# A change to a kernel

A Trainium2 kernel in raw Bass. Each change is traced through the code before it is run; then its result is given, and at the end why.

## The inputs

From the reference program:

~~~python
kernel_name = 'mk_cond_resid_d4_seqx_r8_2f5918'
~~~

The reference program's inputs, by name, type and shape:

~~~text
x: float32 [32, 32, 256]
itok_Bx257_0_4111: int32 [32, 257]
itok_B_37_3939: int32 [32]
itok_B_1_198: int32 [32]
itok_B_0_7: int32 [32]
fside_8xS_0: float32 [8, 32]
L0_cond_Wq: float32 [256, 256]
L0_cond_Wk: float32 [128, 256]
L0_cond_Wv: float32 [128, 256]
L0_cond_Wo: float32 [256, 256]
L0_cond_q_norm_scale: float32 [32]
L0_cond_k_norm_scale: float32 [32]
L0_cond_k_blocks: float32 [4112, 4, 16, 32]
L0_cond_v_blocks: float32 [4112, 4, 16, 32]
L1_cond_weights: float32 [200, 32, 32]
L2_cond_weights: float32 [8, 32, 32]
L3_cond_Wg: float32 [256, 1024]
L3_cond_Wu: float32 [256, 1024]
L3_cond_Wd: float32 [1024, 256]
L3_cond_Ag: float32 [8, 256, 16]
L3_cond_Bg: float32 [8, 16, 1024]
L3_cond_Au: float32 [8, 256, 16]
L3_cond_Bu: float32 [8, 16, 1024]
L3_cond_Ad: float32 [8, 1024, 16]
L3_cond_Bd: float32 [8, 16, 256]
~~~

## The kernel

This version passes the check below. Parts that the changes do not touch are left out, as marked.

~~~python
from contextlib import ExitStack
import concourse.bass as bass
import numpy as np
from concourse import mybir
F32 = mybir.dt.float32
F16 = mybir.dt.float16
F32R = mybir.dt.float32r
I32 = mybir.dt.int32
ALU = mybir.AluOpType
ACT = mybir.ActivationFunctionType
AX = mybir.AxisListType
P = 128
B, T, D = 32, 32, 256
H, G, HD = 8, 4, 32
GS = H // G
HALF = HD // 2
BLOCK, WINDOW = 16, 128
NBLK = 257
CACHE_BLOCKS = 16 * NBLK
GB = P // T
NG = B // GB
NPAIR = NG // 2
KD = D // P
SPAN = WINDOW + T
SLOTS = 12
BT = 8
NT = B // BT
BP = BT * SLOTS
# ... lines 29 to 31 left out
KV = 2 * G * HD
BELEMS = G * BLOCK * HD
OLD_ROWS = B * SLOTS * BLOCK
NEW_ROWS = B * T
TILE_ROWS = BP * BLOCK
# ... lines 37 to 40 left out
SCALE = 256.0 ** -0.5
EPS = 1e-6
THETA = 10000.0
BIG = 2.0 ** 100
TWO_PI = 2.0 * np.pi
# ... lines 46 to 52 stand in the diff
        where[name] = (at, at + n)
        at += n
    return where, at
C128, C128_N = layout([("ident", P), ("hide", SPAN), ("posbig", SPAN), ("pair", 2), ("sample", GB),
                       ("tok", 1), ("adapter", 1), ("freq", HALF)])
C96, C96_N = layout([("slot", 1), ("table", NT), ("own", NT * BLOCK), ("writer", BT * WS), ("off", BLOCK),
                     ("wslot", 1), ("wrow", 1)])
C32, C32_N = layout([("tok_b", P), ("blk_b", BP), ("wrt_b", NW), ("of_len", NG + NT + 1 + B), ("group", GB * NG)])
def tables():
    p = np.arange(P)
    a = np.zeros((P, C128_N), np.float32)
    def put(arr, where, name, v):
        lo, hi = where[name]
        arr[:, lo:hi] = v
    i = np.arange(SPAN)[None, :]
    t = (p % T)[:, None]
    put(a, C128, "ident", np.eye(P))
# ... lines 70 to 79 left out
    tile = np.arange(NT)[None, :]
# ... lines 81 to 95 left out
    put(c, C32, "of_len", np.concatenate([s // GB == np.arange(NG)[None, :], s // BT == np.arange(NT)[None, :],
                                          np.ones((B, 1)), np.eye(B)], axis=1))
    g = np.arange(GB * NG)[None, :]
    put(c, C32, "group", s == (g % NG) * GB + g // NG)
# ... lines 100 to 115 left out
FIRST_ORDER = (
    [("use", "a"), "lora", ("shift", 1), "adapt", ("place", 1), ("now", 0), ("spread", 0), ("use", "b"),
     ("use", "gu0"), "gate0", "up0", "gate1",
     "up1", "gate2", "up2", ("split", "ad"), ("kt", 0), "gate3", ("scores", 0), ("den", 0), "up3", ("fetch", 1), ("spread", 1),
     ("use", "gu1"), "gate4", "up4", "gate5", ("split", "d"), ("pt0", 0), "up5", ("pt1", 0), "gate6", "up6", ("pv", 0),
     ("split", "bd"), ("wo", 0), "gate7", ("mix1", 0), "up7", ("mix2", 0), ("ahead", 0), ("use", "d"), "down00",
     ("xt", 0), "down01", ("kt", 1), ("xf", 0), ("scores", 1), ("den", 1), "down10", ("use", "ad"), "down_lora0", ("pt0", 1),
# ... lines 123 to 130 stand in the diff
    with ctx:
        def sb(name, shape, dt=F32):
            return ctx.enter_context(nc.sbuf_tensor(name, shape, dt))
        def share(*layers):
            sizes, made = [], []
            for layer in layers:
                with ExitStack() as inner:
                    made.append([inner.enter_context(nc.sbuf_tensor(name, shape, dt)) for name, shape, dt in layer])
                sizes.append(sum(-(-int(np.prod(shape[1:])) * (2 if dt == F16 else 4) // 32) * 8
                                 for _, shape, dt in layer))
            sb(f"place_of_{layers[0][0][0]}", [P, max(sizes)])
            return made
        def sem(name):
            return ctx.enter_context(nc.semaphore(name))
        kv_rows = nc.dram_tensor("kv_rows", (OLD_ROWS + NEW_ROWS, KV), F32, kind="Internal").ap()
        row_table = nc.dram_tensor("row_table", (B, SLOTS * BLOCK), F32, kind="Internal").ap()
        mix_rows = nc.dram_tensor("mix_rows", (2, B, T * T), F32, kind="Internal").ap()
# ... lines 148 to 152 left out
        def c1(name):
            return k128[:, C128[name][0]:C128[name][1]]
        def c9(name):
            return k96[:, C96[name][0]:C96[name][1]]
# ... lines 157 to 167 stand in the diff
        (wo_raw,), (a_high,) = share([("wo_raw", [P, 2, GS, G * HD], F32)],
                                     [("a_high", [P, 2 * KD * NR], F32R)])
        w_o = sb("w_o", [P, GS, D])
        (early,), (gu_high,) = share([("early", [P, 2 * BELEMS], F32)],
                                     [("gu_high", [P, 2 * KD, FF], F32R)])
        (angle, turn, rest, sincos), (moved,), (d_high, b_high) = share(
            [("angle", [P, NG, HALF], F32), ("turn", [P, 2, NG, HALF], F32), ("rest", [P, 2, NG, HALF], F32),
             ("sincos", [P, 2, NG, HALF], F32)],
            [("moved", [P, BLOCK * KV], F32)],
            [("d_high", [P, NF * D], F32R), ("b_high", [NR, 2 * FF], F32R)])
        (rope_c, rope_s), (ad_high,) = share(
            [("rope_c", [P, 2, NG, HD], F32), ("rope_s", [P, 2, NG, HD], F32)],
            [("ad_high", [P, NF * NR], F32R)])
        (a_raw,), (a_low,) = share([("a_raw", [P, 2 * KD * NR], F32)], [("a_low", [P, 2 * KD * NR], F32R)])
        (d_raw,), (d_low,) = share([("d_raw", [P, NF * D], F32)], [("d_low", [P, NF * D], F32R)])
        (bd_raw,), (bd_low,) = share([("bd_raw", [NR, D], F32)], [("bd_low", [NR, D], F32R)])
        bd_high = sb("bd_high", [NR, D], F32R)
        lower, upper = slice(0, FF // 2), slice(FF // 2, FF)
        WEIGHTS = {"a": (a_raw[:, :], a_high[:, :], a_low[:, :]), "b": (b_raw[:, :], b_high[:, :], b_low[:, :]),
                   "gu0": (gu_raw[:, :, lower], gu_high[:, :, lower], gu_low[:, :, lower]),
                   "gu1": (gu_raw[:, :, upper], gu_high[:, :, upper], gu_low[:, :, upper]),
                   "ad": (ad_raw[:, :], ad_high[:, :], ad_low[:, :]), "d": (d_raw[:, :], d_high[:, :], d_low[:, :]),
# ... lines 190 to 203 left out
        len_sel = sb("len_sel", [B, NG + NT + 1 + B])
        ad_sel = sb("ad_sel", [B, B])
        len_all = sb("len_all", [P, 80])
        adapt = sb("adapt", [NR, B])
        thresh = sb("thresh", [P, B])
# ... lines 209 to 218 stand in the diff
        slot_i = sb("slot_i", [BP, NT], I32)
        slot_f = sb("slot_f", [BP, NT])
        tidx = sb("tidx", [BP, NT], I32)
        blk_i = sb("blk_i", [BP, NT], I32)
        blk_f = sb("blk_f", [BP, NT])
# ... lines 224 to 231 left out
        (wr_diag, wr_all), (th0, th1, th2, gs0, gs1, lowd_high) = share(
# ... lines 233 to 235 left out
        wid_sel = sb("wid_sel", [BP, NT, BT * WS])
# ... lines 237 to 239 left out
        winner = sb("winner", [BP, NT * BLOCK])
        won = sb("won", [BP, NT * BLOCK])
        rows = sb("rows", [BP, NT * BLOCK])
# ... lines 243 to 247 left out
        near_i = sb("near_i", [P, NG + 1], I32)
        (mix_raw,), (h_low,) = share([("mix_raw", [B, 2, T * T], F32)], [("h_low", [P, NF, PAIR_TOK], F32R)])
        mix_w = sb("mix_w", [P, 2, NG, T])
        side_b = sb("side_b", [B, T])
        bias = sb("bias", [P, NG])
        R = range(2)
# ... lines 254 to 270 stand in the diff
        x2 = [sb(f"x2_{r}", [P, D]) for r in R]
        x3 = [sb(f"x3_{r}", [P, D]) for r in R]
        x3_t = sb("x3_t", [P, KD, 2, P])
        xf_high = sb("xf_high", [P, KD * PAIR_TOK], F32R)
        xf_low = sb("xf_low", [P, KD * PAIR_TOK], F32R)
        (low_raw,), (low_low,) = share([("low_raw", [NR, 2 * PAIR_TOK], F32)],
                                       [("low_low", [NR, 2 * PAIR_TOK], F32R)])
        low_high = sb("low_high", [NR, 2 * PAIR_TOK], F32R)
        (lowd_raw,), (lowd_low,) = share([("lowd_raw", [NR, PAIR_TOK], F32)], [("lowd_low", [NR, PAIR_TOK], F32R)])
        th, gs = (th0, th1, th2), (gs0, gs1)
        hf = [sb(f"hf{r}", [P, PAIR_TOK]) for r in R]
# ... lines 282 to 285 left out
        bank = [ctx.enter_context(nc.psum_tensor(f"bank{n}", [P, 512], F32)) for n in range(8)]
# ... lines 287 to 303 left out
        k_in = sem("k_in")
        v_in = sem("v_in")
        k_moved = sem("k_moved")
        v_moved = sem("v_moved")
        blk_out = sem("blk_out")
        new_out = sem("new_out")
# ... lines 310 to 313 left out
        arg_ready = sem("arg_ready")
        sin_ready = sem("sin_ready")
        rope_ready = sem("rope_ready")
        vk_psum = sem("vk_psum")
        vk_ready = sem("vk_ready")
        q_psum = sem("q_psum")
        q_ready = sem("q_ready")
        sq_ready = sem("sq_ready")
        ssum_ready = sem("ssum_ready")
        meansq_ready = sem("meansq_ready")
        rms_ready = sem("rms_ready")
        cos_ready = sem("cos_ready")
        job_done = sem("job_done")
        qt_psum = sem("qt_psum")
        qt_ready = sem("qt_ready")
# ... lines 329 to 345 left out
        kv_in = [sem(f"kv_in{r}") for r in R]
# ... lines 347 to 395 left out
        def over(ap, axis, n):
            ap = ap.unsqueeze(axis)
            shape = list(ap.shape)
            shape[axis] = n
            return ap.broadcast_to(shape)
        LOW_BANKS, HIGH_BANKS = bank[0:4], bank[4:8]
        FFN_BANKS = bank[4:8]
        SCORE = slice(0, 2 * SPAN)
        block = ctx.enter_context(nc.Block())
        def blocks_of(table, t0, t1):
            v = table.rearrange("(t b) (j o) -> (b j) t o", t=NT, o=BLOCK)[:, t0:t1, :]
# ... lines 407 to 411 left out
        def _(sp):
            sp.dma_start(len_i[:, :], lens.rearrange("(b o) -> b o", o=1)).then_inc(small_in, 16)
            sp.dma_start(k32[:, :], c32).then_inc(small_in, 16)
            sp.dma_start(k96[:, :], c96).then_inc(small_in, 16)
            sp.dma_start(k128[:, :], c128).then_inc(k128_in, 16)
            sp.dma_start(xs[:, :, :], x.rearrange("(g s) t d -> (s t) g d", s=GB)).then_inc(x_in, 16)
            sp.dma_start(wv_raw[:, :], Wv).then_inc(wvkq_in, 16)
            sp.dma_start(wk_raw[:, :], Wk).then_inc(wvkq_in, 16)
            sp.dma_start(wq_raw[:, :, :], Wq.rearrange("(a p) d -> p a d", p=P)).then_inc(wvkq_in, 16)
            for a in range(2):
                for h in range(GS):
# ... lines 423 to 434 stand in the diff
                lo = t * TILE_ROWS + (NEW_ROWS if t else 0)
                sp.dma_start(kv_rows[lo:lo + TILE_ROWS, :].rearrange("(p o) c -> p (o c)", o=BLOCK),
                             kv_blk[:, :, :].rearrange("p o c -> p (o c)")).then_inc(blk_out, 16)
            def rows_out_to_table(t0, t1):
                sp.wait_ge(rows_ready, 1 if t0 == 0 else 2)
                sp.dma_start(blocks_of(row_table, t0, t1), blocks_of_rows(t0, t1)).then_inc(rows_out, 16)
            def rows_back(t1):
# ... lines 442 to 451 stand in the diff
                for k in range(KD):
                    at = (a * KD + k) * NR
                    sp.dma_start(a_raw[:, at:at + NR].rearrange("p (n r) -> p n r", r=RANK),
                                 src[:, k * P:(k + 1) * P, :].rearrange("n p r -> p n r")).then_inc(w_in["a"], 16)
# ... lines 456 to 462 stand in the diff
                sp.dma_start(gu_raw[:, a * KD:(a + 1) * KD, :], src.rearrange("(k p) f -> p k f", p=P)
                             ).then_inc(w_in["gu"], 16)
            block_rows(3)
            rows_out_to_table(1, NT)
            sp.dma_start(d_raw[:, :].rearrange("p (k d) -> p k d", k=NF), Wd.rearrange("(k p) f -> p k f", p=P)
                         ).then_inc(w_in["d"], 16)
            rows_back(NT)
            for k in range(NF):
                sp.dma_start(ad_raw[:, k * NR:(k + 1) * NR].rearrange("p (n r) -> p n r", r=RANK),
                             Ad[:, k * P:(k + 1) * P, :].rearrange("n p r -> p n r")).then_inc(w_in["ad"], 16)
            sp.dma_start(bd_raw[:, :], Bd.rearrange("n r f -> (n r) f")).then_inc(w_in["bd"], 16)
            def store(m):
                for r in R:
                    sp.wait_ge(y_ready, 2 * m + r + 1)
                    sp.dma_start(out[bass.ds(m * 2 * GB + GB * r, GB), :, :].rearrange("s t d -> (s t) d"),
                                 xs[:, bass.ds(2 * m + r, 1), :].rearrange("p a d -> p (a d)")).then_inc(y_out, 16)
            with sp.Fori(0, NPAIR) as m:
                store(m)
            sp.wait_ge(y_out, 16 * NG)
# ... lines 482 to 488 left out
        def _(pool):
# ... lines 490 to 492 left out
            for t in range(NT):
# ... lines 494 to 496 left out
            pool.wait_ge(blk_in, 16 * NT)
            def load_blocks(t):
                for dst, src, seen, done in ((k_raw, kb, k_moved, k_in), (v_raw, vb, v_moved, v_in)):
                    if t:
                        pool.wait_ge(seen, t)
# ... lines 502 to 518 stand in the diff
            pool.wait_ge(mix_idx_in, 32)
            for n, (w, i) in enumerate(((w1, cond_i), (w2, subj_i))):
                pool.indirect_dma_start(mix_raw[:, n, :], None, w.rearrange("n c d -> n (c d)"),
# ... lines 522 to 528 stand in the diff
            def prepare(n, r, pair):
                table_rows = kv_rows if pair is not None else kv_rows[0:TILE_ROWS + NEW_ROWS, :]
                if pair is not None:
                    pool.wait_ge(kv_in[r], pair * (GB + 1) * 16)
# ... lines 533 to 545 left out
            def spread_q(n, r):
                for h in range(GS):
                    src = q_t[:, bass.ds(n, 1), h, :].rearrange("p a (s t) -> p (a s) t", s=GB)
                    pool.tensor_tensor(q_bd[r][:, :, :, h, :], over(src, 2, 2),
                                       over(over(c1("pair"), 1, GB), 3, T), ALU.mult).then_inc(qbd_ready, 1)
            def spread_w(n, r):
                for w in range(2):
                    src = mix_w[:, w, bass.ds(n, 1), :].rearrange("p a d -> p (a d)")
                    pool.tensor_tensor(w_mix[r][:, w, :, :], over(src, 1, GB), over(c1("sample"), 2, T),
                                       ALU.mult).then_inc(wmix_ready, 1)
            def normalise(n, r):
                for half in range(2):
                    pool.wait_ge(rden_ready, 2 * n + half + 1)
                    s = slice(2 * half, 2 * half + 2)
                    v = prob[r][:, s, :, 0:P].rearrange("p s c i -> p (s c) i")
                    scale = rden[r][:, 4 * half:4 * half + 4]
                    pool.tensor_tensor(v, v, over(scale, 2, P), ALU.mult).then_inc(prob_ready, 1)
                    pool.tensor_tensor(prob_near[r][:, :, s, :].rearrange("p c s i -> p s c i"),
                                       prob[r][:, s, :, P:SPAN],
                                       over(scale.rearrange("p (s c) -> p s c", c=2), 3, T),
                                       ALU.mult).then_inc(prob_ready, 1)
            def keep(n, r):
                pool.wait_ge(x3_ready, n + 1)
                pool.tensor_copy(xs[:, bass.ds(n, 1), :].rearrange("p a d -> p (a d)"), x3[r][:, :]).then_inc(x3_kept, 1)
            pool.wait_ge(qt_ready, 1)
            for r in R:
# ... lines 572 to 578 stand in the diff
            def pair_steps(order, m):
                for step in order:
                    if step[0] == "load":
                        load_blocks(step[1])
                    elif step[0] == "split" and SPLITS[step[1]] == "pool":
                        take_low(pool, step[1])
                    elif step[0] == "place":
                        pool.wait_ge(place_ready, 5)
                        pool.wait_ge(blk_out, 16 * NT)
                        pool.wait_ge(qt_ready, NT)
# ... lines 589 to 602 left out
            for r in R:
# ... lines 604 to 606 left out
            with pool.Fori(1, NPAIR - 1) as m:
                pair_steps(LOOP_ORDER, m)
            pool.wait_ge(kv_in[0], (NPAIR + 1) * (GB + 1) * 16)
        @block.scalar
        def _(act):
# ... lines 612 to 615 left out
            for n in range(2):
                act.wait_ge(xt_psum, 2 * n + 1)
                act.copy(x_t[:, n, 0:4, :].rearrange("p g t -> p (g t)"), bank[1 + 2 * n][:, :]).then_inc(xt_ready, 1)
            act.wait_ge(w_psum, 1)
            act.copy(w_vkq[:, :, 0:KV], bank[5][:, :].rearrange("p (k c) -> p k c", k=KD)).then_inc(w_ready, 1)
            act.wait_ge(arg_ready, 1)
# ... lines 622 to 638 stand in the diff
                         ).then_inc(q_ready, 1)
            def move_k(t):
# ... lines 641 to 651 stand in the diff
                src = bank[1 + i][:, :].rearrange("p (t c) -> p t c", t=2)
                act.copy(new_kv[:, 2 * i:2 * i + 2, G * HD:KV], src[:, :, 0:G * HD])
# ... lines 654 to 695 stand in the diff
                    act.wait_ge(kt_psum, n + 1)
                    act.copy(k_t[r][:, :, 0:P], b[0][:, :].rearrange("p (s i) -> p s i", s=GB)).then_inc(far_kt_ready, 1)
                elif stage == "scores":
                    for half in range(2):
                        act.wait_ge(ntop_ready, 2 * n + half + 1)
                        for j in range(4 * half, 4 * half + 4):
                            v = prob[r][:, j // 2, j % 2, :]
# ... lines 703 to 705 left out
                elif stage == "pt0":
                    act.wait_ge(pfar_psum, 2 * n + 1)
                    act.copy(p_far[r][:, 0:2, :].rearrange("p s c -> p (s c)"), b[2][:, :]).then_inc(pfar0_ready, 1)
                elif stage == "pv":
                    act.wait_ge(o_psum, n + 1)
                    act.copy(o_t[r][:, :, :, :].rearrange("p h s t -> p s h t"),
                             b[1][:, 0:2 * P].rearrange("p (s h t) -> p s h t", s=GB, h=GS)).then_inc(o_ready, 1)
                elif stage == "xt":
# ... lines 714 to 716 left out
                    act.copy(x3_t[:, :, r, :], b[0][:, 0:2 * P].rearrange("p (k t) -> p k t", k=KD)
                             ).then_inc(x3t_ready, 1)
                elif stage == "xf":
                    act.wait_ge(x3t_ready, n + 1)
                    act.copy(xf_half(xf_high, r), x3_t[:, :, r, :]).then_inc(xfhigh_ready, 1)
            def take_high(name):
                act.wait_ge(w_in[name[0:2] if name in ("gu0", "gu1") else name], 16 * LOADS[name])
                if name in ("gu0", "gu1"):
                    act.wait_ge(v_moved, NT)
                    act.wait_ge(k_moved, NT)
                if name in ("b", "d"):
                    act.wait_ge(blk_out, 16 * NT)
                act.copy(WEIGHTS[name][1], WEIGHTS[name][0]).then_inc(high_ready, 1)
            def h_high_part(m, f):
                act.wait_ge(hf_ready, NF * m + f + 1)
                act.copy(h_high[:, f, :], hf[f % 2][:, :]).then_inc(hhigh_ready, 1)
            def ffn(piece, m):
                if piece == "adapt":
                    act.wait_ge(lowraw_ready, m + 1)
                    act.copy(low_high[:, :], low_raw[:, :]).then_inc(lowhigh_ready, 1)
# ... lines 737 to 745 left out
                elif piece == "down_lora1":
                    act.wait_ge(lowdraw_ready, m + 1)
                    act.copy(lowd_high[:, :], lowd_raw[:, :]).then_inc(lowdhigh_ready, 1)
# ... lines 749 to 767 left out
        def _(dve):
            count = [0]
            def then(ins):
                count[0] += 1
                ins.then_inc(vector_order, 1)
                dve.wait_ge(vector_order, count[0])
# ... lines 774 to 778 left out
            dve.tensor_scalar(ad_sel[:, :], c3("of_len")[:, NG + NT + 1:], subj_f[:, 0:1], None,
                              ALU.mult).then_inc(sel_ready, 1)
# ... lines 781 to 787 left out
            dve.scalar_tensor_tensor(tidx[:, :], slot_f[:, :], float(NBLK - 1), c9("table"), ALU.min,
                                     ALU.add).then_inc(tidx_ready, 1)
# ... lines 790 to 809 left out
            dve.tensor_copy(w_vkq[:, :, KV:], bank[6][:, :].rearrange("p (k c) -> p k c", k=KD)).then_inc(w_ready, 1)
            def writers():
# ... lines 812 to 815 left out
                then(dve.tensor_scalar(wr_d[:, :], c9("off"), wr_off[:, 0:1], None, ALU.add))
                then(dve.tensor_scalar(wr_e[:, :], wr_d[:, :], c9("wrow"), None, ALU.add))
                then(dve.scalar_tensor_tensor(wr_f[:, :], wr_d[:, :], 0.0, wr_e[:, :], ALU.is_ge, ALU.mult))
                then(dve.scalar_tensor_tensor(wr_e[:, :], wr_d[:, :], float(T - 1), wr_f[:, :], ALU.is_le, ALU.mult))
                dve.tensor_tensor(wr_diag[:, :, :], over(ident[0:BP, 0:NW], 1, BLOCK), over(wr_e[:, :], 2, NW),
                                  ALU.mult).then_inc(diag_ready, 1)
            def writer_blocks():
                dve.wait_ge(blk_in, 16 * NT)
                then(dve.tensor_copy(blk_f[:, :], blk_i[:, :]))
                dve.tensor_tensor(wid_sel[:, :, :], over(c9("writer"), 1, NT), over(blk_f[:, :], 2, BT * WS),
                                  ALU.mult).then_inc(widsel_ready, 1)
            def take_w_o():
                dve.wait_ge(w_psum, 3)
                dve.tensor_copy(w_o[:, :, :].rearrange("p h d -> p (h d)"), bank[7][:, :]).then_inc(w_ready, 1)
            def small_tables():
                then(dve.tensor_scalar(thresh[:, :], len_all[:, 16:16 + B], -BIG, BIG * WINDOW, ALU.mult, ALU.add))
# ... lines 832 to 836 left out
            def move_v(t):
                dve.wait_ge(v_in, 16 * (t + 1))
                if t:
                    dve.wait_ge(blk_out, 16 * t)
# ... lines 841 to 882 stand in the diff
                dve.wait_ge(job_done, j + 1)
            def find_winners(t):
                then(dve.tensor_scalar(same[:, :], wid_all[:, :], blk_f[:, t:t + 1], None, ALU.is_equal))
                then(dve.tensor_tensor(cand[:, :, :], wr_all[:, :, :], over(same[:, :], 1, BLOCK), ALU.mult))
                then(dve.tensor_reduce(winner[:, t * BLOCK:(t + 1) * BLOCK], cand[:, :, :], AX.X, ALU.max))
            def number_rows(t0, t1):
                c = slice(t0 * BLOCK, t1 * BLOCK)
                own = c9("own")[:, c]
                then(dve.tensor_scalar(won[:, c], winner[:, c], 0.0, None, ALU.is_gt))
                then(dve.scalar_tensor_tensor(winner[:, c], winner[:, c], float(TILE_ROWS - 1), own, ALU.add,
                                              ALU.subtract))
                then(dve.tensor_tensor(winner[:, c], winner[:, c], won[:, c], ALU.mult))
                dve.tensor_tensor(rows[:, c], winner[:, c], own, ALU.add).then_inc(rows_ready, 1)
            def shift_rows(ns):
                width = SLOTS * BLOCK
                for k in (3, 2, 1, 0):
# ... lines 899 to 901 left out
                    last = dve.scalar_tensor_tensor(row_b[0:ns, 0:width], row_d[0:ns, 0:width], bits[0:ns, k:k + 1],
                                                    row_b[0:ns, 0:width], ALU.mult, ALU.add)
# ... lines 904 to 908 left out
            then(dve.tensor_scalar(scale_qk[:, :, :], scale_qk[:, :, :], 1.0, None, ALU.add))
            then(dve.tensor_scalar(scale_sw[:, :, 0:HALF], scale_qk[:, :, HALF:HD], -1.0, None, ALU.mult))
            then(dve.tensor_copy(scale_sw[:, :, HALF:HD], scale_qk[:, :, 0:HALF]))
            dve.wait_ge(sin_ready, 1)
            for n in range(2):
                for dst, trig, s in ((rope_c, 1, scale_qk), (rope_s, 0, scale_sw)):
                    last = dve.tensor_tensor(dst[:, n, :, :].rearrange("p g (a f) -> p g a f", a=2),
                                             over(sincos[:, trig, :, :], 2, 2),
                                             over(s[:, n, :].rearrange("p (a f) -> p a f", a=2), 1, NG), ALU.mult)
                    if (n, trig) != (1, 0):
# ... lines 919 to 946 stand in the diff
                first = isinstance(pair, int) and pair == 0
                if stage == "kt":
                    dve.wait_ge(kt_psum, n + 1)
                    dve.tensor_copy(k_t[r][:, :, P:SPAN], b[1][:, 0:P].rearrange("p (s i) -> p s i", s=GB)
                                    ).then_inc(near_kt_ready, 1)
                    for s in range(GB):
                        last = dve.scalar_tensor_tensor(mask[r][:, s, :], c1("posbig"),
# ... lines 954 to 956 left out
                elif stage == "scores":
                    dve.wait_ge(mask_ready, n + 1)
                    for half in range(2):
                        dve.wait_ge(scores_psum, 2 * n + half + 1)
                        dve.nop(nofuse=True)
                        for j in range(4 * half, 4 * half + 4):
                            s = (j // 2) % 2
                            last = dve.tensor_tensor_reduce(
                                prob[r][:, j // 2, j % 2, :], b[(2, 0)[half] + j % 2][:, s * SPAN:(s + 1) * SPAN],
                                mask[r][:, j // 2, :], 1.0, -3.0e38, ALU.add, ALU.max, top[r][:, j:j + 1])
                        last.then_inc(top_ready, 1)
                        dve.wait_ge(top_ready, 2 * n + half + 1)
                        q = slice(4 * half, 4 * half + 4)
                        dve.tensor_scalar(ntop[r][:, q], top[r][:, q], -SCALE, None, ALU.mult).then_inc(ntop_ready, 1)
                elif stage == "den":
                    for half in range(2):
                        dve.wait_ge(exp_ready, 2 * n + half + 1)
                        q = slice(4 * half, 4 * half + 4)
                        dve.reciprocal(rden[r][:, q], den[r][:, q]).then_inc(rden_ready, 1)
                elif stage == "pt1":
# ... lines 977 to 980 left out
                    dve.tensor_tensor(p_near[r][:, :, :], over(b[0][:, 0:2 * P], 1, GB),
                                      over(c1("sample"), 2, 2 * P), ALU.mult).then_inc(pnear_ready, 1)
                elif stage == "wo":
                    dve.wait_ge(wo_psum, n + 1)
                    dve.tensor_tensor(x1[r][:, :], b[0][:, 0:D], row(xs, n), ALU.add).then_inc(x1_ready, 1)
                elif stage == "mix1":
                    dve.wait_ge(mix1_psum, n + 1)
                    dve.tensor_tensor(x2[r][:, :], b[2][:, 0:D], x1[r][:, :], ALU.add).then_inc(x2_ready, 1)
                elif stage == "mix2":
# ... lines 990 to 993 left out
                    dve.scalar_tensor_tensor(x3[r][:, :], b[3][:, 0:D], bias[:, bass.ds(n, 1)], x2[r][:, :],
                                             ALU.add, ALU.add).then_inc(x3_ready, 1)
# ... lines 996 to 1003 left out
            def h_whole(m, f):
# ... lines 1005 to 1007 left out
                dve.scalar_tensor_tensor(gs[f % 2][:, :], th[f % 3][:, :], 1.0, b[:, 0:PAIR_TOK], ALU.add,
                                         ALU.mult).then_inc(gs_ready, 1)
                dve.wait_ge(gs_ready, at)
                dve.scalar_tensor_tensor(hf[f % 2][:, :], b[:, PAIR_TOK:], 0.5, gs[f % 2][:, :], ALU.mult,
                                         ALU.mult).then_inc(hf_ready, 1)
# ... lines 1013 to 1046 left out
            def steps(order, m, pair):
                first_pair = order is START_ORDER
                for step in order:
# ... lines 1050 to 1062 left out
                    elif step[0] == "place":
# ... lines 1064 to 1066 left out
                        dve.tensor_copy(far_i[:, BT:B], bank[0][:, BT:B]).then_inc(place_ready, 1)
                        dve.tensor_copy(near_i[:, 2:NG], bank[0][:, B + 2:B + NG]).then_inc(place_ready, 1)
# ... lines 1069 to 1078 left out
        def _(pe):
# ... lines 1080 to 1086 left out
            pe.matmul(bank[0][:, 48:48 + B], ones[0:B, :], ad_sel[:, :], start=True, stop=True).then_inc(len_psum, 1)
# ... lines 1088 to 1102 left out
            def turn_w_o():
                pe.wait_ge(wo_in, 64)
                for h in range(GS):
                    for a in range(2):
                        last = pe.transpose(bank[7][:, h * D + a * P:h * D + (a + 1) * P], wo_raw[:, a, h, :], ident)
                last.then_inc(w_psum, 1)
            def project(i, dst, cols, done):
                for t in range(2):
                    for k in range(KD):
                        last = pe.matmul(bank[dst][:, t * D:(t + 1) * D], x_t[:, k, 2 * i + t, :], w_vkq[:, k, cols],
# ... lines 1113 to 1116 left out
            for i in range(2):
                project(i, 1 + i, slice(0, KV), vk_psum)
            pe.wait_ge(diag_ready, 1)
            for n in range(3):
                last = pe.matmul(bank[5 + n][0:BP, :], ones16[:, :],
# ... lines 1122 to 1124 left out
            for i in range(2, 4):
                project(i, 1 + i, slice(0, KV), vk_psum)
            pe.wait_ge(widsel_ready, 1)
            pe.matmul(bank[0][0:BP, 0:NW], ones[0:BP, 0:BP], wid_sel[:, :, :].rearrange("p t w -> p (t w)"),
                      start=True, stop=True).then_inc(wid_psum, 1)
            pe.wait_ge(wr_ready, 3)
            project(0, 5, slice(KV, 512), q_psum)
            turn_w_o()
            project(1, 6, slice(KV, 512), q_psum)
            pe.wait_ge(vk_ready, 2)
# ... lines 1135 to 1147 stand in the diff
                pe.transpose(bank[0][:, 0:ns], row_b[0:ns, 0:P], ident[0:ns, 0:ns])
                for s in range(GB):
                    q = slice(s * T, (s + 1) * T)
                    sel = c3("group")[:, s * NG:(s + 1) * NG]
                    last = pe.matmul(bank[0][q, B:B + n], row_b[0:ns, P:SPAN], sel[0:ns, 0:n], start=True, stop=True,
                                     tile_position=(0, s * T))
                    if with_bias:
                        last = pe.matmul(bank[0][q, B + NG:B + 2 * NG], side_b[:, :], sel, start=True, stop=True,
# ... lines 1156 to 1165 stand in the diff
            pe.wait_ge(w_ready, 3)
            def attention(stage, n, r, b, pair):
                first = isinstance(pair, int) and pair == 0
                if stage == "kt":
                    pe.wait_ge(kv_in[r], (pair + 1) * (GB + 1) * 16)
                    if first:
                        pe.wait_ge(qt_ready, NT)
                    else:
                        pe.wait_ge(x3t_ready, n)
                    for s in range(GB):
                        pe.transpose(b[0][:, s * P:(s + 1) * P], far[r][:, s, 0:G * HD], ident)
                    pe.transpose(b[1][:, 0:P], near[r][:, 0:G * HD], ident).then_inc(kt_psum, 1)
                elif stage == "scores":
# ... lines 1179 to 1181 left out
                    for half in range(2):
                        for s in range(2):
                            for c in range(2):
                                q = slice(64 * c, 64 * c + 64)
                                last = pe.matmul(b[(2, 0)[half] + c][:, s * SPAN:(s + 1) * SPAN],
                                                 q_bd[r][q, 2 * half + s, :, :, :].rearrange("p g h t -> p (g h t)"),
                                                 k_t[r][q, 2 * half + s, :], start=True, stop=True)
# ... lines 1189 to 1341 left out
~~~

## The check

Each version is built for the chip and then run in the instruction-level simulator with its race detector on. The run must end, and the outputs must be finite and agree with the reference within bounds. A version can fail by a data race, a semaphore race, a deadlock, NaN or inf, wrong values, a read of memory that it has not written, or a refusal by the build. The simulator fills memory that was never written with NaN and refuses most reads of bytes that still belong to an earlier tile.

## Change 1, to the kernel above

~~~diff
--- before.py
+++ after.py
@@ -46,7 +46,6 @@
 PI_PARTS = (6.28125, 0.0019350051879882812, 3.019915981956753e-07)
 MAGIC = 1.5 * 2.0 ** 23
 PAIR_TOK = 2 * P
-JOB = 4 * G * HD
 def layout(fields):
     at, where = 0, {}
     for name, n in fields:
@@ -123,8 +122,10 @@
      "down11", ("pt1", 1), "down_lora1", ("use", "bd"), ("pv", 1), ("wo", 1), "tail0", ("mix1", 1), "tail1",
      ("mix2", 1), "tail2", ("xt", 1), ("xf", 1)])
 SPLITS = {"a": "pool", "gu0": "dve", "gu1": "pool", "b": "dve", "ad": "pool", "d": "dve", "bd": "pool"}
-JOBS = [("k", 0), ("k", 4), ("q", 0), ("q", 2), ("q", 4), ("q", 6)]
-POOL_JOBS = 3
+JOBS = [("k", 0, NG), ("q", 0, 2), ("q", 2, NG - 2)]
+JOB_COLS = [n * (G if kind == "k" else H) * HD for kind, _, n in JOBS]
+JOB_AT = [sum(JOB_COLS[:j]) for j in range(len(JOBS) + 1)]
+SQ_AT = [0, JOB_COLS[0], 0]
 def build(nc, x, table, lens, cond, subj, side, Wq, Wk, Wv, Wo, qs, ks, kb, vb, w1, w2,
           Wg, Wu, Wd, Ag, Bg, Au, Bu, Ad, Bd, c128, c96, c32, out):
     ctx = ExitStack()
@@ -157,11 +158,10 @@
         def c3(name):
             return k32[:, C32[name][0]:C32[name][1]]
         ident = c1("ident")
-        ((q_in_f, k_in_f, sq, cos_x, sin_x, q_rot, wq_raw, wk_raw, wv_raw, w_vkq), (gu_raw, b_raw, ad_raw),
+        ((q_in_f, k_in_f, sin_x, wq_raw, wk_raw, wv_raw, w_vkq), (gu_raw, b_raw, ad_raw),
          (gu_low, b_low, ad_low)) = share(
             [("q_in_f", [P, NG, H * HD], F32), ("k_in_f", [P, NG, G * HD], F32),
-             ("sq", [P, JOB], F32), ("cos_x", [P, JOB], F32), ("sin_x", [P, JOB], F32),
-             ("q_rot", [P, 2, GS, G * HD], F32), ("wq_raw", [P, 2, D], F32), ("wk_raw", [P, D], F32),
+             ("sin_x", [P, max(JOB_COLS)], F32), ("wq_raw", [P, 2, D], F32), ("wk_raw", [P, D], F32),
              ("wv_raw", [P, D], F32), ("w_vkq", [P, KD, 512], F32)],
             [("gu_raw", [P, 2 * KD, FF], F32), ("b_raw", [NR, 2 * FF], F32), ("ad_raw", [P, NF * NR], F32)],
             [("gu_low", [P, 2 * KD, FF], F32R), ("b_low", [NR, 2 * FF], F32R), ("ad_low", [P, NF * NR], F32R)])
@@ -209,10 +209,10 @@
         xs = sb("xs", [P, NG, D])
         (x_t,), (h_high,) = share([("x_t", [P, KD, NG, P], F32)], [("h_high", [P, NF, PAIR_TOK], F32R)])
         pos = sb("pos", [P, NG])
-        ssum = sb("ssum", [P, JOB // HD])
-        meansq = sb("meansq", [P, JOB // HD])
-        rms = sb("rms", [P, JOB // HD])
-        rstd = sb("rstd", [P, JOB // HD])
+        ssum = sb("ssum", [P, JOB_AT[-1] // HD])
+        meansq = sb("meansq", [P, JOB_AT[-1] // HD])
+        rms = sb("rms", [P, JOB_AT[-1] // HD])
+        rstd = sb("rstd", [P, JOB_AT[-1] // HD])
         far_probs = sb("far_probs", [P, 2 * GB, 2 * P])
         new_kv = far_probs[:, :, :]
         q_t = sb("q_t", [P, NG, GS, P])
@@ -254,17 +254,18 @@
         idx = [sb(f"idx{r}", [P, GB + 1], I32) for r in R]
         far = [sb(f"far{r}", [P, GB, KV]) for r in R]
         near = [sb(f"near{r}", [P, KV]) for r in R]
-        k_t = [sb(f"k_t{r}", [P, GB, SPAN]) for r in R]
+        (sq, cos_x, q_rot), (k_t0, k_t1, mask0, mask1, prob0, prob1, p_near0, p_near1) = share(
+            [("sq", [P, max(JOB_COLS)], F32), ("cos_x", [P, JOB_AT[-1]], F32), ("q_rot", [P, NG, GS, G * HD], F32)],
+            [(f"k_t{r}", [P, GB, SPAN], F32) for r in R] + [(f"mask{r}", [P, GB, SPAN], F32) for r in R]
+            + [(f"prob{r}", [P, GB, 2, SPAN], F32) for r in R] + [(f"p_near{r}", [P, GB, 2 * P], F32) for r in R])
+        k_t, mask, prob, p_near = (k_t0, k_t1), (mask0, mask1), (prob0, prob1), (p_near0, p_near1)
         q_bd = [sb(f"q_bd{r}", [P, GB, 2, GS, T]) for r in R]
-        mask = [sb(f"mask{r}", [P, GB, SPAN]) for r in R]
-        prob = [sb(f"prob{r}", [P, GB, 2, SPAN]) for r in R]
         prob_near = [sb(f"prob_near{r}", [P, 2, GB, T]) for r in R]
         top = [sb(f"top{r}", [P, GB * 2]) for r in R]
         ntop = [sb(f"ntop{r}", [P, GB * 2]) for r in R]
         den = [sb(f"den{r}", [P, GB * 2]) for r in R]
         rden = [sb(f"rden{r}", [P, GB * 2]) for r in R]
         p_far = [far_probs[:, GB * r:GB * (r + 1), :] for r in R]
-        p_near = [sb(f"p_near{r}", [P, GB, 2 * P]) for r in R]
         o_t = [sb(f"o_t{r}", [P, GS, GB, T]) for r in R]
         w_mix = [sb(f"w_mix{r}", [P, 2, GB, T]) for r in R]
         x1 = [sb(f"x1_{r}", [P, D]) for r in R]
@@ -423,12 +424,11 @@
                     sp.dma_start(wo_raw[:, a, h, :].rearrange("p (g d) -> p g d", g=G),
                                  Wo[a * P:(a + 1) * P, :].rearrange("p (g h d) -> p g h d", g=G, h=GS)[:, :, h, :]
                                  ).then_inc(wo_in, 16)
-            def new_rows(i):
-                sp.wait_ge(vk_ready, 2 * i + 2)
-                sp.wait_ge(job_done, i + 1)
-                lo = TILE_ROWS + 4 * i * P
-                sp.dma_start(kv_rows[lo:lo + 4 * P, :].rearrange("(g p) c -> p g c", p=P),
-                             new_kv[:, 4 * i:4 * i + 4, :]).then_inc(new_out, 16)
+            def new_rows():
+                sp.wait_ge(vk_ready, NPAIR)
+                sp.wait_ge(job_done, 1)
+                sp.dma_start(kv_rows[TILE_ROWS:TILE_ROWS + NEW_ROWS, :].rearrange("(g p) c -> p g c", p=P),
+                             new_kv[:, :, :]).then_inc(new_out, 16)
             def block_rows(t):
                 sp.wait_ge(k_moved, t + 1)
                 sp.wait_ge(v_moved, t + 1)
@@ -442,10 +442,9 @@
                 sp.wait_ge(rows_out, 16 if t1 == 1 else 32)
                 sp.dma_start(row_b[0:t1 * BT, :], row_table[0:t1 * BT, :]).then_inc(rows_in, 16)
             block_rows(0)
-            new_rows(0)
             rows_out_to_table(0, 1)
             rows_back(1)
-            new_rows(1)
+            new_rows()
             block_rows(1)
             sp.wait_ge(kv_in[1], 16 * (GB + 1))
             for a, src in enumerate((Ag, Au)):
@@ -456,7 +455,6 @@
             block_rows(2)
             sp.wait_ge(job_done, len(JOBS))
             sp.wait_ge(q_ready, NT)
-            sp.wait_ge(qt_psum, NT)
             for a, src in enumerate((Bg, Bu)):
                 sp.dma_start(b_raw[:, a * FF:(a + 1) * FF], src.rearrange("n r f -> (n r) f")).then_inc(w_in["b"], 16)
             for a, src in enumerate((Wg, Wu)):
@@ -502,17 +500,11 @@
                     pool.indirect_dma_start(dst[:, :], None, src.rearrange("n g o d -> n (g o d)"),
                                             bass.IndirectOffsetOnAxis(ap=blk_i[:, t:t + 1], axis=0)).then_inc(done, 16)
             def cos_part(j):
-                kind, g = JOBS[j]
-                n, nh, ng, src = (0, G, 4, k_in_f) if kind == "k" else (1, H, 2, q_in_f)
-                if j == 0:
-                    pool.wait_ge(rope_ready, 1)
-                else:
-                    pool.wait_ge(job_done, j)
-                if kind == "k":
-                    pool.wait_ge(vk_ready, g // 2 + 2)
-                else:
-                    pool.wait_ge(q_ready, g // 2 + 1)
-                pool.tensor_tensor(cos_x[:, :].rearrange("p (t h d) -> p t h d", t=ng, d=HD),
+                kind, g, ng = JOBS[j]
+                n, nh, src = (0, G, k_in_f) if kind == "k" else (1, H, q_in_f)
+                pool.wait_ge(rope_ready, 1)
+                pool.wait_ge(vk_ready if kind == "k" else q_ready, (g + ng) // 2)
+                pool.tensor_tensor(cos_x[:, JOB_AT[j]:JOB_AT[j + 1]].rearrange("p (t h d) -> p t h d", t=ng, d=HD),
                                    src[:, g:g + ng, :].rearrange("p t (h d) -> p t h d", d=HD),
                                    over(rope_c[:, n, g:g + ng, :], 2, nh), ALU.mult).then_inc(cos_ready, 1)
             load_blocks(0)
@@ -522,7 +514,7 @@
                                         bass.IndirectOffsetOnAxis(ap=i[:, :], axis=0)).then_inc(mix_in, 16)
             pool.indirect_dma_start(side_b[:, :], None, side,
                                     bass.IndirectOffsetOnAxis(ap=subj_i[:, :], axis=0)).then_inc(side_in, 16)
-            for j in range(POOL_JOBS):
+            for j in range(len(JOBS)):
                 cos_part(j)
             pool.wait_ge(rows_in, 16)
             load_blocks(1)
@@ -572,7 +564,7 @@
                 spread_q(r, r)
             pool.wait_ge(place_ready, 3)
             pool.wait_ge(blk_out, 16)
-            pool.wait_ge(new_out, 32)
+            pool.wait_ge(new_out, 16)
             for r in R:
                 prepare(r, r, None)
             load_blocks(2)
@@ -622,17 +614,17 @@
             act.activation(sincos[:, :, :, :].rearrange("p a g f -> p (a g f)"),
                            rest[:, :, :, :].rearrange("p a g f -> p (a g f)"), ACT.Sin).then_inc(sin_ready, 1)
             def square(j):
-                kind, g = JOBS[j]
-                ng, src = (4, k_in_f) if kind == "k" else (2, q_in_f)
-                if j:
-                    act.wait_ge(ssum_ready, j)
-                if kind == "q":
-                    act.wait_ge(q_ready, g // 2 + 1)
-                act.activation(sq[:, :], src[:, g:g + ng, :].rearrange("p t c -> p (t c)"), ACT.Square
-                               ).then_inc(sq_ready, 1)
+                kind, g, ng = JOBS[j]
+                src = k_in_f if kind == "k" else q_in_f
+                act.wait_ge(vk_ready if kind == "k" else q_ready, (g + ng) // 2)
+                if j == 2:
+                    act.wait_ge(ssum_ready, 2)
+                act.activation(sq[:, SQ_AT[j]:SQ_AT[j] + JOB_COLS[j]],
+                               src[:, g:g + ng, :].rearrange("p t c -> p (t c)"), ACT.Square).then_inc(sq_ready, 1)
             def root(j):
                 act.wait_ge(meansq_ready, j + 1)
-                act.activation(rms[:, :], meansq[:, :], ACT.Sqrt).then_inc(rms_ready, 1)
+                c = slice(JOB_AT[j] // HD, JOB_AT[j + 1] // HD)
+                act.activation(rms[:, c], meansq[:, c], ACT.Sqrt).then_inc(rms_ready, 1)
             def take_q(i):
                 act.wait_ge(q_psum, i + 1)
                 act.copy(q_in_f[:, 2 * i:2 * i + 2, :].rearrange("p t c -> p (t c)"), bank[(5, 6, 1, 2)[i]][:, :]
@@ -641,11 +633,13 @@
                 act.wait_ge(k_in, 16 * (t + 1))
                 if t:
                     act.wait_ge(blk_out, 16 * t)
+                else:
+                    act.wait_ge(rope_ready, 1)
                 act.copy(kv_blk[:, :, 0:G * HD].rearrange("p o (g d) -> p o g d", d=HD),
                          k_raw[:, :].rearrange("p (g o d) -> p o g d", g=G, d=HD)).then_inc(k_moved, 1)
             def take_qt(i):
                 act.wait_ge(qt_psum, i + 1)
-                act.copy(q_t[:, 2 * i:2 * i + 2, :, :].rearrange("p g h t -> p (g h t)"), bank[3 + i % 2][:, :]
+                act.copy(q_t[:, 2 * i:2 * i + 2, :, :].rearrange("p g h t -> p (g h t)"), bank[3 + i][:, :]
                          ).then_inc(qt_ready, 1)
             def take_vk(i):
                 act.wait_ge(vk_psum, i + 1)
@@ -654,42 +648,32 @@
                 act.copy(k_in_f[:, 2 * i:2 * i + 2, :], src[:, :, G * HD:KV]).then_inc(vk_ready, 1)
             take_vk(0)
             take_vk(1)
-            act.wait_ge(vk_ready, 2)
-            square(0)
             act.wait_ge(wr_psum, 1)
             for n in range(3):
                 act.copy(wr_all[:, :, :].rearrange("p o w -> p (o w)")[:, 512 * n:512 * (n + 1)],
                          bank[5 + n][0:BP, :]).then_inc(wr_ready, 1)
-            root(0)
-            move_k(0)
             take_vk(2)
             take_vk(3)
-            act.wait_ge(vk_ready, 4)
+            move_k(0)
+            square(0)
+            for i in range(4):
+                take_q(i)
             square(1)
-            take_q(0)
+            root(0)
             root(1)
-            square(2)
             act.wait_ge(mix_in, 32)
             for n in range(2):
                 act.dma_start(mix_rows[n, :, :], mix_raw[:, n, :]).then_inc(mix_out, 16)
-            root(2)
-            for i in range(1, 4):
-                take_q(i)
+            square(2)
             take_qt(0)
-            square(3)
-            root(3)
             act.wait_ge(mix_out, 32)
             for n in range(2):
                 act.dma_start(mix_w[:, n, :, :],
                               mix_rows[n, :, :].rearrange("(g s) (c d) -> (s c) g d", s=GB, d=T)).then_inc(mix_back, 16)
-            square(4)
+            root(2)
             move_k(1)
-            take_qt(1)
-            root(4)
-            square(5)
-            take_qt(2)
-            root(5)
-            take_qt(3)
+            for i in range(1, 4):
+                take_qt(i)
             def attention(stage, n, r, b, pair):
                 first = isinstance(pair, int) and pair == 0
                 if stage == "kt":
@@ -841,42 +825,35 @@
                 dve.tensor_copy(kv_blk[:, :, G * HD:KV].rearrange("p o (g d) -> p o g d", d=HD),
                                 v_raw[:, :].rearrange("p (g o d) -> p o g d", g=G, d=HD)).then_inc(v_moved, 1)
             def norm_rope(j):
-                kind, g = JOBS[j]
-                n, nh, ng, src = (0, G, 4, k_in_f) if kind == "k" else (1, H, 2, q_in_f)
+                kind, g, ng = JOBS[j]
+                n, nh, src = (0, G, k_in_f) if kind == "k" else (1, H, q_in_f)
+                cols = JOB_COLS[j]
+                c = slice(JOB_AT[j] // HD, JOB_AT[j + 1] // HD)
                 dve.wait_ge(sq_ready, j + 1)
-                dve.tensor_reduce(ssum[:, :], sq[:, :].rearrange("p (a d) -> p a d", d=HD), AX.X, ALU.add
-                                  ).then_inc(ssum_ready, 1)
+                dve.tensor_reduce(ssum[:, c], sq[:, SQ_AT[j]:SQ_AT[j] + cols].rearrange("p (a d) -> p a d", d=HD),
+                                  AX.X, ALU.add).then_inc(ssum_ready, 1)
                 dve.wait_ge(ssum_ready, j + 1)
-                dve.tensor_scalar(meansq[:, :], ssum[:, :], 1.0 / HD, EPS, ALU.mult, ALU.add).then_inc(meansq_ready, 1)
-                if kind == "k":
-                    dve.wait_ge(vk_ready, g // 2 + 2)
-                else:
-                    dve.wait_ge(q_ready, g // 2 + 1)
+                dve.tensor_scalar(meansq[:, c], ssum[:, c], 1.0 / HD, EPS, ALU.mult, ALU.add).then_inc(meansq_ready, 1)
+                dve.wait_ge(vk_ready if kind == "k" else q_ready, (g + ng) // 2)
                 x4 = src[:, g:g + ng, :].rearrange("p t (h d) -> p t h d", d=HD)
-                s4 = sin_x[:, :].rearrange("p (t h d) -> p t h d", t=ng, d=HD)
+                s4 = sin_x[:, 0:cols].rearrange("p (t h d) -> p t h d", t=ng, d=HD)
                 for a in range(2):
                     mine, other = slice(a * HALF, (a + 1) * HALF), slice((1 - a) * HALF, (2 - a) * HALF)
                     then(dve.tensor_tensor(s4[:, :, :, mine], x4[:, :, :, other],
                                            over(rope_s[:, n, g:g + ng, mine], 2, nh), ALU.mult))
-                if j < POOL_JOBS:
-                    dve.wait_ge(cos_ready, j + 1)
-                else:
-                    then(dve.tensor_tensor(cos_x[:, :].rearrange("p (t h d) -> p t h d", t=ng, d=HD), x4,
-                                           over(rope_c[:, n, g:g + ng, :], 2, nh), ALU.mult))
-                then(dve.tensor_tensor(sin_x[:, :], sin_x[:, :], cos_x[:, :], ALU.add))
+                dve.wait_ge(cos_ready, j + 1)
+                then(dve.tensor_tensor(sin_x[:, 0:cols], sin_x[:, 0:cols], cos_x[:, JOB_AT[j]:JOB_AT[j + 1]], ALU.add))
                 dve.wait_ge(rms_ready, j + 1)
-                then(dve.reciprocal(rstd[:, :], rms[:, :]))
-                r4 = rstd[:, :].rearrange("p (t h) -> p t h", t=ng)
+                then(dve.reciprocal(rstd[:, c], rms[:, c]))
+                r4 = rstd[:, c].rearrange("p (t h) -> p t h", t=ng)
                 if kind == "k":
-                    last = dve.tensor_tensor(new_kv[:, g:g + 4, 0:G * HD].rearrange("p t (h d) -> p t h d", d=HD),
+                    last = dve.tensor_tensor(new_kv[:, :, 0:G * HD].rearrange("p t (h d) -> p t h d", d=HD),
                                              s4, over(r4, 3, HD), ALU.mult)
                 else:
-                    if g:
-                        dve.wait_ge(qt_psum, g // 2)
                     for h in range(GS):
-                        last = dve.tensor_tensor(q_rot[:, :, h, :].rearrange("p t (g d) -> p t g d", d=HD),
-                                                 sin_x[:, :].rearrange("p (t g h d) -> p t g h d", t=2, h=GS, d=HD)
-                                                 [:, :, :, h, :],
+                        last = dve.tensor_tensor(q_rot[:, g:g + ng, h, :].rearrange("p t (g d) -> p t g d", d=HD),
+                                                 sin_x[:, 0:cols].rearrange("p (t g h d) -> p t g h d", t=ng, h=GS,
+                                                                            d=HD)[:, :, :, h, :],
                                                  over(r4.rearrange("p t (g h) -> p t g h", h=GS)[:, :, :, h], 3, HD),
                                                  ALU.mult)
                 last.then_inc(job_done, 1)
@@ -919,28 +896,25 @@
                         then(last)
             last.then_inc(rope_ready, 1)
             writer_blocks()
-            norm_rope(0)
-            move_v(0)
             dve.wait_ge(wid_psum, 1)
             then(dve.tensor_copy(wid_all[:, :], bank[0][0:BP, 0:NW]))
+            move_v(0)
             dve.wait_ge(wr_ready, 3)
             find_winners(0)
             number_rows(0, 1)
+            norm_rope(0)
             norm_rope(1)
             take_w_o()
             small_tables()
-            norm_rope(2)
             dve.wait_ge(rows_in, 16)
             shift_rows(BT)
             dve.wait_ge(place_psum, 1)
             dve.tensor_copy(far_i[:, 0:BT], bank[0][:, 0:BT]).then_inc(place_ready, 1)
             dve.tensor_copy(near_i[:, 0:2], bank[0][:, B:B + 2]).then_inc(place_ready, 1)
             dve.tensor_copy(bias[:, :], bank[0][:, B + NG:B + 2 * NG]).then_inc(place_ready, 1)
-            norm_rope(3)
-            norm_rope(4)
+            norm_rope(2)
             move_v(1)
             find_winners(1)
-            norm_rope(5)
             def row(ap, n):
                 return ap[:, bass.ds(n, 1), :].rearrange("p a d -> p (a d)")
             def attention(stage, n, r, b, pair):
@@ -1135,13 +1109,10 @@
             project(2, 1, slice(KV, 512), q_psum)
             project(3, 2, slice(KV, 512), q_psum)
             def turn_q(i):
-                pe.wait_ge(job_done, 3 + i)
-                if i >= 2:
-                    pe.wait_ge(qt_ready, i - 1)
                 for t in range(2):
                     for h in range(GS):
-                        last = pe.transpose(bank[3 + i % 2][:, (t * GS + h) * P:(t * GS + h + 1) * P],
-                                            q_rot[:, t, h, :], ident)
+                        last = pe.transpose(bank[3 + i][:, (t * GS + h) * P:(t * GS + h + 1) * P],
+                                            q_rot[:, 2 * i + t, h, :], ident)
                 last.then_inc(qt_psum, 1)
             def place(ns, with_bias):
                 n = ns // GB
@@ -1156,10 +1127,13 @@
                                          tile_position=(0, s * T))
                 last.then_inc(place_psum, 1)
             pe.wait_ge(vk_ready, 4)
+            pe.wait_ge(job_done, 2)
             turn_q(0)
             pe.wait_ge(shift_ready, 1)
             pe.wait_ge(side_in, 16)
             place(BT, True)
+            pe.wait_ge(job_done, 3)
+            pe.wait_ge(q_ready, 4)
             for i in range(1, 4):
                 turn_q(i)
             pe.wait_ge(place_ready, 3)
~~~

### Trace

1. Hunks in order.
 - Constants: `JOB` and `POOL_JOBS` go; `JOBS` becomes three entries, with `JOB_COLS`, `JOB_AT`, `SQ_AT`.
 - First share: `sq`, `cos_x`, `q_rot` leave, `sin_x` grows. `ssum`, `meansq`, `rms`, `rstd` grow.
 - New share: `sq`/`cos_x`/`q_rot` lie over `k_t`, `mask`, `prob`, `p_near`.
 - SP: one `new_rows`, moved after `rows_back(1)`; the `qt_psum` wait before the `b_raw` load is gone.
 - Pool: `cos_part` for all jobs; `new_out` wait is 16.
 - Act: `square`, `root`, `move_k(0)`, `take_qt` banks, new order.
 - DVE: `norm_rope` by slices, new order.
 - - PE: `turn_q` uses banks 3 to 6; its `job_done` waits move outside and its `qt_ready` wait goes.

2. Numbers. NG = 8, G = 4, H = 8, HD = 32. `JOB_COLS` = 8*128 = 1024, 2*256 = 512, 6*256 = 1536. `JOB_AT` = 0, 1024, 1536, 3072. `SQ_AT` = 0, 1024, 0, inside `sq` of 1536. Statistic slices are 0:32, 32:48, 48:96 of 96. Each `ssum` slice matches cols/32.

3. Space. The new overlay's first layer is 1536 + 3072 + 2048 = 6656 words; the second is 1280 + 1280 + 2560 + 2048 = 7168, exactly what the four pairs took separately. The first share's first layer falls from 7168 to 6656 words. The statistics grow by 4 * 80 * 4 = 1280 bytes. The total cannot be formed because many allocations are left out; growth is at most 1280 bytes.

4. Does the overlay let a new tenant write before `sq`, `cos_x`, `q_rot` are finished? Offsets in words: `sq` 0..1536, `cos_x` ..4608, `q_rot` ..6656; `k_t` 0..1280, `mask` ..2560, `prob` ..5120, `p_near` ..7168. The first printed writers are in stage "kt": Act `k_t` after `kt_psum`, DVE `k_t` and `mask` after `dve.wait_ge(kt_psum, n + 1)`. For pair 0, PE does `pe.wait_ge(qt_ready, NT)` with NT = 4 before the transposes that raise `kt_psum`. `qt_ready` = 4 follows `take_qt(3)`, hence all `turn_q` reads of `q_rot`, hence `job_done` 3. `job_done` 3 follows the last `cos_x` read, and `ssum_ready` 3 follows the last `sq` read. `prob` and `p_near` come after scores. Ordered across all engines.

5. Statistics chain. Act `square(0)` waits `vk_ready` (0+8)//2 = 4, `square(1)` waits `q_ready` 1, `square(2)` waits `q_ready` 4 and `ssum_ready` 2. Job 2 rewrites `sq[0:1536]`, over jobs 0 and 1; `ssum_ready` 2 comes after both reductions. Jobs 0 and 1 use disjoint columns. `root` and `rstd` use disjoint slices. `sin_x` is reused per job, but DVE ends each job with `dve.wait_ge(job_done, j + 1)`.

6. Pool `cos_x`: slices 0:1024, 1024:1536, 1536:3072 are disjoint, so the dropped `job_done` waits are not needed for reuse. `rope_ready` covers `rope_c`; the `vk_ready`/`q_ready` waits cover the sources. DVE waits `cos_ready` j+1. All operands are SBUF, legal for GpSimd.

7. Was the early `move_k(0)` protected only by `root(0)` before? `kv_blk`'s definition is left out; by its size it fits `moved`, which lies over `sincos`. The added `act.wait_ge(rope_ready, 1)` orders Act after DVE's last `sincos` read. DVE's own `move_v(0)` follows `writer_blocks`, whose `then` waits on a DVE instruction issued after the rope ones, and then `then(...wid_all...)`. The Trainium skill warns that the DRAIN after every DVE op does not make a same-engine read-after-write safe, but these waits are semaphore waits, and VectorE is strict FIFO.

8. First share: may SP load `b_raw`/`gu_raw` without `qt_psum`? That wait guarded `q_rot`, now elsewhere. `job_done` 3 covers DVE's reads, plus Pool's via `cos_ready` and Act's via `sq_ready`. `q_ready` 4 covers PE's `w_vkq` reads via `q_psum`. Closed.

9. PSUM. `turn_q(0)` writes bank 3, last read by `take_vk(2)`: `pe.wait_ge(vk_ready, 4)`. `turn_q(1)` uses bank 4, read by `take_vk(3)`: same wait. `turn_q(2)` and `(3)` use banks 5 and 6, read by `take_q(0)` and `(1)`: `pe.wait_ge(q_ready, 4)`. Removing `qt_ready, i - 1` fits four distinct banks. Could later FFN or attention matmuls strike bank 5 or 6 while `take_qt(2..3)` reads? Printed "kt" waits `qt_ready` 4; `START_ORDER`'s steps are left out, and FIRST_ORDER's FFN work follows it. The Trainium skill's PSUM page makes two engines in one bank and quadrant a collision, and these waits separate them. Bank 0: `wid_all` is read before `shift_rows`, and `place` waits `shift_ready`.

10. Deadlock walk. Act: `take_vk(0..1)`, `wr_psum`, `take_vk(2..3)`; PE supplies these with `diag_ready` from DVE's earlier `writers`. `move_k(0)` needs `rope_ready`, which needs `sin_ready`, issued earlier on Act. `square(0)`, then `take_q(0..3)`: PE's four projections need `wr_ready` 3, `wo_in`, `vk_ready` 2, none behind. `root(0)` needs `meansq` 1, which DVE gives after `sq_ready` 1. DVE job 0 then needs `rms_ready` 1 and `cos_ready` 1; both come. `root(1)` likewise after DVE starts job 1. `square(2)` needs `ssum_ready` 2, `take_qt(0)` needs `job_done` 2: given.

11. Continued. DVE waits `rows_in` 16: SP needs `k_moved` 1, `v_moved` 1, `rows_ready` 1, all before `norm_rope(0)`; `new_rows` stands behind `rows_back(1)`. `place_psum` 1 needs `turn_q(0)` and `side_in`. `norm_rope(2)` needs `sq_ready` 3, `cos_ready` 3, `rms_ready` 3; Act's `root(2)` has only `mix_out` in front besides `take_qt(0)`. PE then takes `job_done` 3. `move_k(1)` needs `k_in` 32; Pool's `load_blocks(1)` needs `rows_in` and the moved counts at 1. SP's `block_rows(1)` then gets `k_moved` 2, and `kv_in[1]` comes from Pool's `prepare` with `place_ready` 3, `new_out` 16. No cycle.

12. Values. `new_rows` writes 1024 rows as (8 p), equal to the two former halves. It waits `vk_ready` 4 and `job_done` 1, so K and V halves of `new_kv` are both there. `new_out` reaches 16 with one DMA, matching Pool. `p_far` reuses `far_probs` only after gathers that waited on `new_out`. `q_rot[:, g:g + ng, h, :]` and `q_rot[:, 2 * i + t, h, :]` agree: job 1 fills 0:2 for `turn_q(0)`, job 2 fills 2:8 for the rest. `spread_q` for n = 0, 1 reads `q_t[:, 0:2]` after `qt_ready` 1. Patterns keep at most three free dims.

13. Weighing. No fault was followed to a failure. The riskiest access is `k_t`/`mask`/`prob` written over `q_rot` and `cos_x`, closed by `pe.wait_ge(qt_ready, NT)` ahead of `kt_psum`; second is banks 5 and 6, closed by `pe.wait_ge(q_ready, 4)`. The residue is left-out lines and the 1280 bytes. The forecast is that it passes.

Verdict before the run: it passes the check (chance of passing: 86 in 100).

### Result

The version passed the check.

## Why change 1 passed

A near version failed with a data race:

~~~text
RaceCondition: Single-core race (core 0)
WRITE(moved) without proper synchronization with prior op READ(rest) which is Activation instruction #8, but this WRITE is only synchronized with Activation instructions through #7.
Prior Instruction I-574 : ACT Activation wait:S[arg_ready]>=1 out=[dt.float32@sincos_set:[[256, 128], [1, 256]]] in=[dt.float32@rest_set:[[256, 128], [1, 256]], 0, 1, 0] func=ActivationFunctionType.Sin  update:S[sin_ready]++1
Current Instruction I-592 : ACT TensorCopy wait:S[k_in]>=16 out=[dt.float32@moved_set:[[4096, 96], [256, 16], [1, 128]]] in=[dt.float32@early_set:[[4096, 96], [32, 16], [512, 4], [1, 32]]]  update:S[k_moved]++1
~~~

From that version to this one:

~~~diff
--- before.py
+++ after.py
@@ -634,4 +634,6 @@
                 if t:
                     act.wait_ge(blk_out, 16 * t)
+                else:
+                    act.wait_ge(rope_ready, 1)
                 act.copy(kv_blk[:, :, 0:G * HD].rearrange("p o (g d) -> p o g d", d=HD),
                          k_raw[:, :].rearrange("p (g o d) -> p o g d", g=G, d=HD)).then_inc(k_moved, 1)
~~~

`move_k(0)` is the easiest place to break. `moved` (4096 words per partition) shares its space with `angle`, `turn`, `rest` and `sincos`, at words 0, 128, 384 and 640. K goes to the first 128 words of every 256, so it covers 512..640 of `rest` and 768..896 of `sincos`.

In the kernel before the change `root(0)` stood before `move_k(0)`. Its `meansq_ready` comes from the DVE, which had already passed `dve.wait_ge(sin_ready, 1)`. The change moves `move_k(0)` ahead of `root(0)`.

The near version waited there only for `k_in`, which does not cover `Sin`. Its message pairs I-574, the `Sin` that reads `rest`, with I-592, the copy into `moved`, which is synchronized only through Activation instruction #7. The differing lines `else:` and `act.wait_ge(rope_ready, 1)` close this: `rope_ready` is raised after the DVE waited for `sin_ready`, so `Sin` is complete. The same wait covers the DVE's `sincos` reads, a second conflict that the message does not name.

The rule, from the message, is that program order between two compute instructions of the Activation engine does not count as synchronization. The skill page calls ScalarE strict FIFO, which is weaker than completion; the effect on a chip was not run.

The new overlay holds because `pe.wait_ge(qt_ready, NT)` precedes `kt_psum`.

The trace in hindsight. The forecast was right. Step 7 decided it. It took `kv_blk` to be `moved` from its size, the definition being left out, and the message confirms that. It named only the DVE's `sincos` read; the message names the Activation engine's own read of `rest`, which the same wait closes.

Step 13 is false in "`k_t`/`mask`/`prob` written over `q_rot` and `cos_x`": `k_t` takes words 0 to 1280, inside `sq` (0 to 1536). `mask` meets `sq` and `cos_x`; `prob` meets `cos_x` and `q_rot`; `p_near` meets `q_rot`. The closing wait still covers all of them.

The pass settles the unformed space total of step 3 and, for the simulator only, steps 4, 9 and 12, which rested partly on left-out stages.

To carry over. When a reorder takes an instruction ahead of a step whose wait also ordered a shared buffer, check every earlier access to each overlaid tensor, the same engine's own reads included, and name the wait or the explicit drain that now covers it.
